# Two hidden-activation buffer sets for the expert FFN of every row, with the Vector schedule of the middle rows reordered to match

A Trainium2 kernel in raw Bass, reviewed for correctness before it was run.

## The reference

~~~python
import numpy as np
import jax
import jax.numpy as jnp
def _softmax(x, axis=-1):
    return jax.nn.softmax(x, axis=axis)
def _gelu(x):
    return jax.nn.gelu(x, approximate=True)
def _silu(x):
    return jax.nn.silu(x)
def _sigmoid(x):
    return jax.nn.sigmoid(x)
def _layernorm(x, axis=-1, eps=1e-05):
    m = jnp.mean(x, axis=axis, keepdims=True)
    v = jnp.var(x, axis=axis, keepdims=True)
    return (x - m) / jnp.sqrt(v + eps)
def _scatter_add(tgt, idx, src, axis=0):
    return tgt.at[idx].add(src)
def _segment_sum(src, seg, n):
    return jax.ops.segment_sum(src, seg, n)
kernel_name = 'mk_macaron_d1_jaxref_r4_38c966'
def setup_inputs(seed: int=0):
    np.random.seed(seed)
    _w = jnp.asarray
    def _L0_attn_setup():
        import jax, jax.numpy as jnp
        import numpy as np
        NUM_HEADS = 16
        CHUNK = 64
        RMS_EPS = 1.1920928955078125e-07
        def _forward(x, w_in, w_out):
            B, S, D = x.shape
            H, hd, C = (NUM_HEADS, D // NUM_HEADS, CHUNK)
            proj = x @ w_in.T
            q, k, v, a, g = jnp.split(proj, 5, axis=-1)
            rs = lambda t: t.reshape(B, S, H, hd)
            q, k, v, a, g = map(rs, (q, k, v, a, g))
            q = q * jax.lax.rsqrt(jnp.mean(q * q, axis=-1, keepdims=True) + RMS_EPS)
            k = jnp.tanh(k)
            a = jnp.clip(jax.nn.sigmoid(a + 2.0), 0.6, 0.9995)
            u = k * v
            NC = S // C
            a_r = a.reshape(B, NC, C, H, hd).transpose(1, 0, 2, 3, 4)
            u_r = u.reshape(B, NC, C, H, hd).transpose(1, 0, 2, 3, 4)
            def step(state, au):
                a_c, u_c = au
                prefix = jnp.cumprod(a_c, axis=1)
                acc = jnp.cumsum(u_c / jnp.maximum(prefix, 1e-06), axis=1)
                states = prefix * (state[:, None] + acc)
                return (states[:, -1], states)
            state0 = jnp.zeros((B, H, hd), dtype=jnp.float32)
            _, mem = jax.lax.scan(step, state0, (a_r, u_r))
            memory = mem.transpose(1, 0, 2, 3, 4).reshape(B, S, H, hd)
            gate = jax.nn.sigmoid(g)
            y = gate * (q * memory) + (1.0 - gate) * v
            return y.reshape(B, S, D) @ w_out.T
        key = jax.random.key(seed)
        k1, k2, k3 = jax.random.split(key, 3)
        B, S, D = (2, 1024, 512)
        x = jax.random.normal(k1, (B, S, D), dtype=jnp.float32)
        w_in = jax.random.normal(k2, (5 * D, D), dtype=jnp.float32) * 0.02
        w_out = jax.random.normal(k3, (D, D), dtype=jnp.float32) * 0.02
        return {'x': x, 'w_in': w_in, 'w_out': w_out}
    _L0_attn_in = _L0_attn_setup()
    def _L0_ffn_setup():
        import jax, jax.numpy as jnp
        import numpy as np
        B, S, D, E, TOPK, H = (8, 512, 512, 8, 2, 16)
        DH = D // H
        FH = D // H
        ROUTE_LEN = 512
        key = jax.random.key(seed)
        ks = jax.random.split(key, 8)
        s = 0.02
        return {'x': jax.random.normal(ks[0], (B, S, D), jnp.float32), 'switch_w': jax.random.normal(ks[1], (E, D * ROUTE_LEN), jnp.float32) * s, 'switch_b': jnp.zeros((E,), jnp.float32), 'w1': jax.random.normal(ks[2], (E, FH, DH), jnp.float32) * s, 'b1': jnp.zeros((E, FH), jnp.float32), 'w2': jax.random.normal(ks[3], (E, DH, FH), jnp.float32) * s, 'b2': jnp.zeros((E, DH), jnp.float32), 'w3': jax.random.normal(ks[4], (D, D), jnp.float32) * s, 'b3': jnp.zeros((D,), jnp.float32)}
    _L0_ffn_in = _L0_ffn_setup()
    _d = {'L0_attn_x': _L0_attn_in['x'], 'L0_attn_w_in': _L0_attn_in['w_in'], 'L0_attn_w_out': _L0_attn_in['w_out'], 'L0_ffn_switch_w': _L0_ffn_in['switch_w'], 'L0_ffn_switch_b': _L0_ffn_in['switch_b'], 'L0_ffn_w1': _L0_ffn_in['w1'], 'L0_ffn_b1': _L0_ffn_in['b1'], 'L0_ffn_w2': _L0_ffn_in['w2'], 'L0_ffn_b2': _L0_ffn_in['b2'], 'L0_ffn_w3': _L0_ffn_in['w3'], 'L0_ffn_b3': _L0_ffn_in['b3']}
    _x0 = _d['L0_attn_x']
    _d['L0_attn_x'] = jax.random.normal(jax.random.fold_in(jax.random.key(seed), 1), (4, 512, 512), dtype=_x0.dtype)
    del _x0
    return _d
def reference(L0_attn_x, L0_attn_w_in, L0_attn_w_out, L0_ffn_switch_w, L0_ffn_switch_b, L0_ffn_w1, L0_ffn_b1, L0_ffn_w2, L0_ffn_b2, L0_ffn_w3, L0_ffn_b3):
    def _L0_attn_ref(x, w_in, w_out):
        import jax, jax.numpy as jnp
        import numpy as np
        NUM_HEADS = 16
        CHUNK = 64
        RMS_EPS = 1.1920928955078125e-07
        def _forward(x, w_in, w_out):
            B, S, D = x.shape
            H, hd, C = (NUM_HEADS, D // NUM_HEADS, CHUNK)
            proj = x @ w_in.T
            q, k, v, a, g = jnp.split(proj, 5, axis=-1)
            rs = lambda t: t.reshape(B, S, H, hd)
            q, k, v, a, g = map(rs, (q, k, v, a, g))
            q = q * jax.lax.rsqrt(jnp.mean(q * q, axis=-1, keepdims=True) + RMS_EPS)
            k = jnp.tanh(k)
            a = jnp.clip(jax.nn.sigmoid(a + 2.0), 0.6, 0.9995)
            u = k * v
            NC = S // C
            a_r = a.reshape(B, NC, C, H, hd).transpose(1, 0, 2, 3, 4)
            u_r = u.reshape(B, NC, C, H, hd).transpose(1, 0, 2, 3, 4)
            def step(state, au):
                a_c, u_c = au
                prefix = jnp.cumprod(a_c, axis=1)
                acc = jnp.cumsum(u_c / jnp.maximum(prefix, 1e-06), axis=1)
                states = prefix * (state[:, None] + acc)
                return (states[:, -1], states)
            state0 = jnp.zeros((B, H, hd), dtype=jnp.float32)
            _, mem = jax.lax.scan(step, state0, (a_r, u_r))
            memory = mem.transpose(1, 0, 2, 3, 4).reshape(B, S, H, hd)
            gate = jax.nn.sigmoid(g)
            y = gate * (q * memory) + (1.0 - gate) * v
            return y.reshape(B, S, D) @ w_out.T
        return _forward(x, w_in, w_out)
    def _L0_ffn_ref(x, switch_w, switch_b, w1, b1, w2, b2, w3, b3):
        import jax, jax.numpy as jnp
        import numpy as np
        B, S, D, E, TOPK, H = (8, 512, 512, 8, 2, 16)
        DH = D // H
        FH = D // H
        ROUTE_LEN = 512
        b, s, d = x.shape
        x0 = x[:, :ROUTE_LEN].reshape(b, -1)
        logits = x0 @ switch_w.T + switch_b
        probs = jax.nn.softmax(logits, axis=-1)
        gate, top_idx = jax.lax.top_k(probs, TOPK)
        xh = x.reshape(b, s, H, DH).transpose(0, 2, 1, 3)
        w1s, b1s = (w1[top_idx], b1[top_idx])
        w2s, b2s = (w2[top_idx], b2[top_idx])
        h = jnp.einsum('bhsd,bkfd->bkhsf', xh, w1s) + b1s[:, :, None, None, :]
        h = jax.nn.gelu(h, approximate=False)
        o = jnp.einsum('bkhsf,bkdf->bkhsd', h, w2s) + b2s[:, :, None, None, :]
        o = (o * gate[:, :, None, None, None]).sum(axis=1)
        o = o.transpose(0, 2, 1, 3).reshape(b, s, d)
        out = x + o
        return out @ w3.T + b3
    x = L0_attn_x
    x = x + 0.5 * _L0_ffn_ref(_layernorm(x, axis=-1), L0_ffn_switch_w, L0_ffn_switch_b, L0_ffn_w1, L0_ffn_b1, L0_ffn_w2, L0_ffn_b2, L0_ffn_w3, L0_ffn_b3)
    x = x + _L0_attn_ref(_layernorm(x, axis=-1), L0_attn_w_in, L0_attn_w_out)
    x = x + 0.5 * _L0_ffn_ref(_layernorm(x, axis=-1), L0_ffn_switch_w, L0_ffn_switch_b, L0_ffn_w1, L0_ffn_b1, L0_ffn_w2, L0_ffn_b2, L0_ffn_w3, L0_ffn_b3)
    return x
_drawn_inputs = setup_inputs
def setup_inputs(seed=0):
    import zlib
    import numpy as np
    out = dict(_drawn_inputs(seed))
    spreads = {'L0_ffn_switch_b': (0.0, 0.1),
     'L0_ffn_b1': (0.0, 0.8),
     'L0_ffn_b2': (0.0, 0.1),
     'L0_ffn_b3': (0.0, 0.1)}
    factors = {'L0_ffn_w1': 8.0, 'L0_ffn_w2': 8.0}
    for name, (base, spread) in spreads.items():
        noise = np.random.default_rng([zlib.crc32(name.encode()), seed]).standard_normal(out[name].shape)
        drawn = base * np.exp(spread * noise) if base else spread * noise
        out[name] = jnp.asarray(drawn.astype(out[name].dtype))
    for name, factor in factors.items():
        out[name] = (out[name] * factor).astype(out[name].dtype)
    return out
~~~

## The kernel before

This version passed the check below.

Parts that the change does not touch are left out, as marked.

~~~python
from contextlib import ExitStack
import concourse.bass as bass
from concourse import mybir
P = 128
ALU = mybir.AluOpType
ACT = mybir.ActivationFunctionType
AX = mybir.AxisListType
F32 = mybir.dt.float32
F32R = mybir.dt.float32r
BF16 = mybir.dt.bfloat16
B, S, D = 4, 512, 512
NT = S // P
KC = D // P
E, TOPK = 8, 2
HD = 32
HPC = P // HD
CHUNK = 64
ROLES = 5
GUARD = 1e-6
LN_EPS = 1e-5
RMS_EPS = 1.1920928955078125e-07
A_MIN, A_MAX = 0.6, 0.9995
LEAST = 1.2e-38
FB = HD + 1
RT = 4
RC = HD // RT
TABLES = D + 2 * FB * E + 2 * E
PAIR = 2
HALF = PAIR * HD
RAW_SLOT = (2, 0, 1, 1)
JOB_Q, JOB_A, JOB_V, JOB_K, JOB_G = range(ROLES)
IN_JOBS = ROLES * KC
H_JOBS = TOPK * KC
class Steps:
    def __init__(self, eng, sem):
        self.eng, self.sem, self.base, self.n = eng, sem, 0, 0
    def mark(self, ins):
        self.n += 1
        ins.then_inc(self.sem, 1)
        return self.base + self.n
    def wait(self, value):
        self.eng.wait_ge(self.sem, value)
    def do(self, ins):
        self.wait(self.mark(ins))
def macaron_kernel(nc, x, w_in, w_out, switch_w, tables_in, w3, out):
    x2_dram = nc.dram_tensor("x2_dram", (B, S, D), F32).ap()
    with ExitStack() as ctx:
        def sb(name, shape, dt=F32, into=ctx):
            return into.enter_context(nc.sbuf_tensor(name, shape, dt))
        def sem(name):
            return ctx.enter_context(nc.semaphore(name))
        with ExitStack() as region:
            route_w = sb("route_w", [P, NT, D // HD, E, HD], into=region)
        with ExitStack() as region:
            z_hi1 = sb("z_hi1", [P, KC, S], F32R, into=region)
            z_lo1 = sb("z_lo1", [P, KC, S], F32R, into=region)
            xa1 = sb("xa1", [P, NT, D], into=region)
            xt_hi1 = sb("xt_hi1", [P, KC, S], F32R, into=region)
            xt_lo1 = sb("xt_lo1", [P, KC, S], F32R, into=region)
            hf1 = sb("hf1", [P, TOPK, S], into=region)
            h_hi1 = sb("h_hi1", [P, TOPK, S], F32R, into=region)
            h_lo1 = sb("h_lo1", [P, TOPK, S], F32R, into=region)
        win_hi = sb("win_hi", [P, KC, ROLES, KC, P], F32R)
        win_lo = sb("win_lo", [P, KC, ROLES, KC, P], BF16)
        gt = sb("gt", [P, S])
        starts = sb("starts", [P, S])
        w3_hi = sb("w3_hi", [P, KC, D], F32R)
        with ExitStack() as region:
            x_chunk2 = sb("x_chunk2", [P, B, D], into=region)
        with ExitStack() as region:
            w3_raw = sb("w3_raw", [P, KC, D], into=region)
        w3_lo = sb("w3_lo", [P, KC, D], F32R)
        wo_hi = sb("wo_hi", [P, KC, D], F32R)
        with ExitStack() as region:
            x_chunk3 = sb("x_chunk3", [P, B, D], into=region)
        with ExitStack() as region:
            wo_raw = sb("wo_raw", [P, KC, D], into=region)
        wo_lo = sb("wo_lo", [P, KC, D], F32R)
        xa = sb("xa", [P, NT, D])
        x1 = sb("x1", [P, NT, D])
        xnw = sb("xnw", [P, NT * D])
        with ExitStack() as region:
            xnr = sb("xnr", [P, NT * D], into=region)
        z_lo = sb("z_lo", [P, KC, S], F32R)
        with ExitStack() as region:
            xh = sb("xh", [P, KC, S], F32R, into=region)
            xl = sb("xl", [P, KC, S], F32R, into=region)
            xbf = sb("xbf", [P, KC, S], BF16, into=region)
            prod = sb("prod", [P, TOPK, FB, E], into=region)
            w_diag = sb("w_diag", [P, TOPK, PAIR, HD], into=region)
            sb("diag_pad", [P, P], into=region)
            sb("gv_pad", [P, S], into=region)
            sb("r1_pad", [P, 2048 - TOPK * FB * E - TOPK * P - S], into=region)
            pref = sb("pref", [P, S], into=region)
            kt = sb("kt", [P, S], into=region)
# ... lines 96 to 102 left out
        xt_lo = sb("xt_lo", [P, KC, S], F32R)
        hf = sb("hf", [P, TOPK, S])
        h_hi = sb("h_hi", [P, TOPK, S], F32R)
        h_lo = sb("h_lo", [P, TOPK, S], F32R)
        z_hi = sb("z_hi", [P, KC, S], F32R)
        with ExitStack() as region:
            raw = sb("raw", [P, 3, ROLES * KC * P], into=region)
        with ExitStack() as region:
            prod_late = sb("prod_late", [P, TOPK, FB, E], into=region)
            w_diag_late = sb("w_diag_late", [P, TOPK, PAIR, HD], into=region)
            set1 = [sb("w1_sel1", [P, TOPK, HD], into=region), sb("w2_sel1", [P, FB], into=region),
                    sb("w1_hi1", [P, P], F32R, into=region), sb("w1_lo1", [P, P], F32R, into=region),
                    sb("w2_hi1", [P, 3, HALF], F32R, into=region), sb("w2_lo1", [P, 3, HALF], F32R, into=region)]
        y_hi = sb("y_hi", [P, KC, S], F32R)
        y_lo = sb("y_lo", [P, KC, S], F32R)
        x1p = sb("x1p", [P, NT, D])
        with ExitStack() as region:
            xn_0 = sb("xn_0", [P, NT * D], into=region)
# ... lines 121 to 138 left out
        pair_of = sb("pair_of", [P, PAIR])
        set0 = [sb("w1_sel0", [P, TOPK, HD]), sb("w2_sel0", [P, FB]),
                sb("w1_hi0", [P, P], F32R), sb("w1_lo0", [P, P], F32R),
                sb("w2_hi0", [P, 3, HALF], F32R), sb("w2_lo0", [P, 3, HALF], F32R)]
# ... lines 143 to 149 left out
        neg_half = sb("neg_half", [P, NT * HPC])
        ms = sb("ms", [P, NT * HPC])
        rs = sb("rs", [P, NT * HPC])
        two = sb("two", [P, 1])
        rms_eps = sb("rms_eps", [P, 1])
        table_out = sb("table_out", [P, 1])
        part = sb("part", [P, E])
        lmix = sb("lmix", [P, B, E])
        lg = sb("lg", [P, B, E])
        probs = sb("probs", [P, B, E])
        eq = sb("eq", [P, B, E])
        ahead = sb("ahead", [P, E, E])
        half_of = sb("half_of", [P, 1])
        red = sb("red", [P, B])
        fence = sb("fence", [P, 1])
        place = sb("place", [P, B, E])
        pick_g = sb("pick_g", [P, B, E])
        gate_p = sb("gate_p", [P, B])
        b2_col = sb("b2_col", [P, B])
        b2_row = sb("b2_row", [P, 1])
        def weights(of):
            return dict(sel=of[0:2], w1_hi=of[2], w1_lo=of[3], w2_hi=of[4], w2_lo=of[5])
        ffn0 = dict(weights(set0), z_hi=z_hi, z_lo=z_lo, xt_hi=xt_hi,
                    xt_lo=xt_lo, prod=prod, w_diag=w_diag)
        late0 = dict(ffn0, prod=prod_late, w_diag=w_diag_late)
        late1 = dict(weights(set1), z_hi=z_hi1, z_lo=z_lo1, xt_hi=xt_hi1,
                     xt_lo=xt_lo1, prod=prod_late, w_diag=w_diag_late)
        hid0 = (hf, h_hi, h_lo)
        hid1 = (hf1, h_hi1, h_lo1)
        first_chunk = [xa, x1p, x_chunk2, x_chunk3]
        def is_late(f):
            return isinstance(f, int) and f >= B
        def ffn_set(f):
            return (late1 if f % 2 else late0) if is_late(f) else ffn0
        def ffn_input(f):
            if isinstance(f, int) and f > B:
                return ((xa1, s_xa1, 16), (x1p, s_xa2, 16), (xa, s_xa, 16 * (B + 1)))[f - B - 1]
            if isinstance(f, int) and f == 0:
                return xa, s_x0, NT - 1
            return xa, s_xa, 16 * f
        def is_first(f):
            return isinstance(f, int) and f == 0
        def hid_bufs(f):
            return 2 if is_late(f) or is_first(f) else 1
        def hid_set(f, c):
            return hid1 if hid_bufs(f) == 2 and c % 2 else hid0
        banks = [ctx.enter_context(nc.psum_tensor(f"bank{i}", [P, 512], F32)) for i in range(8)]
        in_bank = banks[0:4]
        t_bank = banks[4:6]
        o_bank = banks[6:8]
        x_bank = t_bank + in_bank[0:2]
        h_bank = in_bank[2:4]
        s_small = sem("s_small")
        s_b3l = sem("s_b3l")
        s_xr = [sem(f"s_xr{i}") for i in range(2)]
        s_xc = [sem(f"s_xc{t}") for t in range(NT)]
        s_x0 = sem("s_x0")
        SW_PARTS = [1, 1, 4, 4]
        s_sw = [[sem(f"s_sw{t}_{i}") for i in range(parts)] for t, parts in enumerate(SW_PARTS)]
        s_swl = sem("s_swl")
        s_xa = sem("s_xa")
        s_xa1 = sem("s_xa1")
        s_xa2 = sem("s_xa2")
        s_raw = [sem(f"s_raw{i}") for i in range(6)]
        s_x2 = sem("s_x2")
        s_out = [sem(f"s_out{t}") for t in range(NT)]
        s_pc = sem("s_pc")
        s_b3 = sem("s_b3")
        s_w3h = sem("s_w3h")
        s_woh = sem("s_woh")
        s_whi = sem("s_whi")
        s_wlo = sem("s_wlo")
        s_w3l = sem("s_w3l")
        s_wol = sem("s_wol")
        s_rv = sem("s_rv")
        s_rp = sem("s_rp")
        s_rn = sem("s_rn")
        s_rs2 = sem("s_rs2")
        s_rna = sem("s_rna")
        s_rm = sem("s_rm")
        s_mix = sem("s_mix")
        s_lg = sem("s_lg")
        s_sh = sem("s_sh")
        s_exp = sem("s_exp")
        s_sel = [sem("s_sel1"), sem("s_sel2")]
        s_b1 = sem("s_b1")
        s_xn = sem("s_xn")
        s_xb = sem("s_xb")
# ... lines 238 to 242 left out
        s_hh = sem("s_hh")
        s_hl = sem("s_hl")
        s_ob = sem("s_ob")
        s_obf = sem("s_obf")
        s_zh = sem("s_zh")
# ... lines 248 to 272 left out
        FIRST = ["O0", "O1", "O2", "O3", "W0", "W1", "W2", "W3"]
        ROW = ["A0", "A1", "O0", "O1", "O2", "A2", "O3", "W0", "W1", "W2", "W3", "A3"]
        ROW_OUT = ["A0", "A1", "A2", "W0", "W1", "W2", "W3", "A3"]
# ... lines 276 to 289 left out
        def b2_of(f):
            if isinstance(f, int):
                return b2_col[:, f % B:f % B + 1]
            return b2_row[:]
        def job_ffn(f, name):
            if is_late(f):
                return job_late(f, name)
            return job_first(name) if isinstance(f, int) and f == 0 else job_row(f - 1, name)
# ... lines 298 to 302 left out
        EVENTS = [(0, t, 0, B) for t in range(NT)]
        EVENTS += [(1, t, 0, B - 1) for t in range(NT)]
        EVENTS += [(1, t, B - 1, B) for t in range(NT)]
        FEW, LAST = NT, 2 * NT
# ... lines 307 to 313 left out
        LATE_PIECES = []
# ... lines 315 to 322 left out
        def _(sp):
            def row_of(src, f):
                return src[f].rearrange("(t p) d -> p t d", p=P)
            def chunk_load(src, t, rows):
                dst = xa if t % 2 == 0 else x1p
                sp.dma_start(dst[:, 0:rows], src[0:rows, t * P:(t + 1) * P, :].rearrange("b p d -> p b d")
                             ).then_inc(s_xr[t % 2], 16)
# ... lines 330 to 356 left out
            sp.dma_start(raw[:, 1, :], w_in[3]).then_inc(s_raw[5], 16)
            def store_x2(b, t, src, job):
                sp.wait_ge(s_obf, job + 1)
                sp.dma_start(x2_dram[b, t * P:(t + 1) * P, :], src[:, t, :]).then_inc(s_x2, 16)
            with sp.Fori(0, B - 1) as b:
                sp.wait_ge(s_obf, b * len(ROW) + row_base)
                sp.dma_start(xa[:], row_of(x, b + 1)).then_inc(s_xa, 16)
                for t in range(NT):
                    store_x2(b, t, x1p, job_row(b, f"A{t}"))
            sp.wait_ge(s_x2, 16 * NT * (B - 1))
            sp.wait_ge(s_obf, last_base)
# ... lines 368 to 395 left out
            sp.wait_ge(s_rna, 2)
            sp.dma_start(x1p[:], row_of(x2_dram, 2)).then_inc(s_xa2, 16)
            for f in range(B, 2 * B):
                for t in range(NT):
                    sp.wait_ge(s_obf, job_late(f, f"W{t}") + 1)
                    sp.dma_start(out[f - B, t * P:(t + 1) * P, :], x1[:, t, :]).then_inc(s_out[t], 16)
                if f == B:
                    sp.wait_ge(s_x2, 16 * NT * B)
# ... lines 404 to 407 left out
        def _(pe):
# ... lines 409 to 459 left out
            def hidden(f, c, after_row):
# ... lines 461 to 465 left out
                for k in range(PAIR):
                    if after_row is not None and c == 0:
                        pe.wait_ge(s_ina, IN_JOBS * after_row + 19 + k)
                    elif not (isinstance(f, int) and f == 0 and c == 0):
                        pe.wait_ge(s_gelu, H_JOBS * f + PAIR * (c - 1) + k + 1)
                half = [slice(k * HALF, (k + 1) * HALF) for k in range(PAIR)]
                dst = [h_bank[k][:] for k in range(PAIR)]
# ... lines 473 to 479 left out
            def experts_out(f, c):
# ... lines 481 to 484 left out
                for k in range(PAIR):
                    pe.wait_ge(s_hl, H_JOBS * f + PAIR * c + k + 1)
                    out_cols = slice(HALF, 3 * HALF) if k == 0 else slice(0, 2 * HALF)
                    mm = mm3(pe, x_bank[c][:], use["w2_hi"][:].rearrange("p j c -> p (j c)")[:, out_cols],
                             use["w2_lo"][:].rearrange("p j c -> p (j c)")[:, out_cols], hi[:, k, :],
                             lo[:, k, :], False, k == PAIR - 1, True)
                mm.then_inc(s_ob, 1)
            def project(t, bank, a_hi, a_lo, w_hi, w_lo, chunks=range(KC), chunk_wait=lambda k: None):
                tok = slice(t * P, (t + 1) * P)
                for k in chunks:
# ... lines 495 to 497 left out
                if chunks[-1] == KC - 1:
                    mm.then_inc(s_ob, 1)
            def w3_tile(f, t, bank, free):
                use = ffn_set(f)
                def z_ready(k):
                    if t == 0:
                        pe.wait_ge(s_obf, job_ffn(f, f"O{k}") + 1)
                if free is not None:
                    pe.wait_ge(s_obf, free + 1)
# ... lines 507 to 515 left out
            def t2(b, t):
                if t == 0:
                    pe.wait_ge(s_gelu, H_JOBS * (b + 1))
                pe.wait_ge(s_xn1, NT * b + t + 1)
                for c in range(KC):
# ... lines 521 to 542 left out
            IN_HEAD = (JOB_Q, JOB_A)
# ... lines 544 to 653 left out
            logits(0)
            hidden(0, 0, None)
            hidden(0, 1, None)
            for c in range(KC):
                experts_out(0, c)
                if c < 2:
                    hidden(0, c + 2, None)
            pe.wait_ge(s_w3h, 1)
            pe.wait_ge(s_w3l, 1)
            for t in range(NT):
                if t == 3:
                    t2(0, 0)
                w3_tile(0, t, out_bank(f"W{t}"), job_first(f"W{t - 2}") if t >= 2 else None)
            for t in range(1, NT - 1):
                t2(0, t)
# ... lines 669 to 676 left out
            for t, chunks in ((0, most_k), (1, most_k), (2, most_k), (0, last_k), (1, last_k),
                              (3, most_k), (2, last_k), (3, last_k)):
                if chunks is most_k:
                    if t < 2:
                        pe.wait_ge(s_obf, last_base)
                    else:
                        pe.wait_ge(s_mse if t == 2 else s_qn, KC * B)
                elif t == 0:
                    pe.wait_ge(s_yh, KC * B)
                    pe.wait_ge(s_yl, KC * B)
                out_tile(B - 1, t, last_bank[t], chunks)
            route(1)
            logits(1)
            hidden(B, 0, B - 1)
            hidden(B, 1, B - 1)
            for f in range(B, 2 * B):
                for c in range(KC):
                    if f > B:
                        w3_late(f - 1, c)
                    experts_out(f, c)
                    if c == 0 and f > B:
                        t1(f, KC - 1, None, True)
                    if c >= 1 and f + 1 < 2 * B:
                        t1(f + 1, c - 1, None, True)
                    if c < 2:
                        hidden(f, c + 2, None)
                    elif f + 1 < 2 * B:
                        hidden(f + 1, c - 2, None)
            for t in range(NT):
                w3_late(2 * B - 1, t)
        @block.scalar
        def _(act):
            def load_table(func):
                act.activation(table_out[:], two[:], func)
            def route_exp(phase):
                act.wait_ge(s_sh, phase + 1)
                act.activation(probs[:], lg[:], ACT.Exp).then_inc(s_exp, 1)
            def t1_out(f, c):
                use = ffn_set(f)
                act.wait_ge(s_t1, KC * f + c + 1)
                act.activation(use["xt_hi"][:, c, :], x_bank[c][:], ACT.Copy).then_inc(s_t1e, 1)
            def gelu(f, c):
                if c == 0:
                    act.wait_ge(s_b1, f + 1)
                for k in range(TOPK):
                    act.wait_ge(s_h, H_JOBS * f + TOPK * c + k + 1)
                    if not (is_first(f) and c < 2):
                        act.wait_ge(s_hl, H_JOBS * f + TOPK * (c - hid_bufs(f)) + k + 1)
                    act.activation(hid_set(f, c)[0][:, k, :], h_bank[k][:], ACT.Gelu,
                                   bias=ffn_set(f)["sel"][1][:, HD:FB]).then_inc(s_gelu, 1)
            def hidden_hi(f, c, read_job):
                src, hi, _ = hid_set(f, c)
                if read_job is not None:
                    act.wait_ge(s_ob, read_job + 1)
                for k in range(TOPK):
                    act.wait_ge(s_gelu, H_JOBS * f + TOPK * c + k + 1)
                    act.activation(hi[:, k, :], src[:, k, :], ACT.Copy).then_inc(s_hh, 1)
            def second_hi(f, c):
                src, hi, _ = hid_set(f, c)
                if c == 0:
                    act.wait_ge(s_sel[1], f + 1)
                elif c >= hid_bufs(f):
                    act.wait_ge(s_ob, job_ffn(f, f"O{c - hid_bufs(f)}") + 1)
                act.wait_ge(s_gelu, H_JOBS * f + TOPK * c + TOPK)
                act.activation(hi[:, 1, :], src[:, 1, :], ACT.Copy).then_inc(s_hh, 1)
            def z_out(f, c):
                act.wait_ge(s_ob, job_ffn(f, f"O{c}") + 1)
                use = ffn_set(f)
                act.activation(use["z_hi"][:, c, :], x_bank[c][:], ACT.Identity,
                               bias=b2_of(f)).then_inc(s_zh, 1)
            def ffn(f, begun):
                t1_out(f, 0)
                load_table(ACT.Gelu)
                t1_out(f, 1)
                begun()
                t1_out(f, 2)
                gelu(f, 0)
                second_hi(f, 0)
                t1_out(f, 3)
                gelu(f, 1)
                second_hi(f, 1)
                for c in range(KC):
                    z_out(f, c)
                    if c < 2:
                        gelu(f, c + 2)
                        second_hi(f, c + 2)
            def t2_out(b):
                for t in range(NT):
                    act.wait_ge(s_t2, NT * b + t + 1)
                    src = in_bank[t][:].rearrange("p (c s) -> p c s", c=KC)
                    cols = slice(t * P, (t + 1) * P)
                    act.activation(xh[:, :, cols], src, ACT.Copy).then_inc(s_t2h, 1)
                    act.activation(xbf[:, :, cols], src, ACT.Copy).then_inc(s_t2a, 1)
            def y_out(b, c):
                act.wait_ge(s_y, KC * b + c + 1)
                act.activation(y_hi[:, c, :], yt[:], ACT.Copy).then_inc(s_yh, 1)
            def group(b, c):
                def bank(r):
                    act.wait_ge(s_in, IN_JOBS * b + ROLES * c + r + 1)
                    return in_bank[(ROLES * c + r) % 4][:]
                src = bank(JOB_Q)
                if c >= 1:
                    act.wait_ge(s_ms, KC * b + c)
                act.activation(q_sq[:], src, ACT.Square).then_inc(s_sq, 1)
                if c >= 1:
# ... lines 782 to 801 left out
                act.activation(gt[:], src, ACT.Sigmoid).then_inc(s_ina, 1)
            def attention(b, between=lambda c: None):
                for c in range(KC):
                    group(b, c)
# ... lines 806 to 859 left out
            def route_norm(t):
                act.wait_ge(s_rs2, t + 1)
                for b in range(B - 1):
                    dst = xn_of[1][t][:].rearrange("p (d b c) -> p d b c", b=B, c=RC)[:, :, b, :]
                    src = (xa if t % 2 == 0 else x1p)[:, b, :].rearrange("p (d c) -> p d c", c=RC)
                    ins = act.activation(dst, src, ACT.Identity, scale=rstd[:, b, t:t + 1], bias=shift[:, b, t:t + 1])
                ins.then_inc(s_rna, 1)
            def row_norm(f, row, dst):
# ... lines 868 to 873 left out
                for t in range(NT):
                    act.activation(dst[:, t * D:(t + 1) * D], src[:, t, :], ACT.Identity,
                                   scale=rstd[:, row, t:t + 1], bias=shift[:, row, t:t + 1]).then_inc(s_xn, 1)
            attention(B - 1, lambda c: route_norm(c) if c == 2 else None)
            y_out(B - 1, KC - 1)
            route_norm(NT - 1)
# ... lines 880 to 886 left out
            for c in range(2):
                gelu(B, c)
                hidden_hi(B, c, None)
            for f in range(B, 2 * B):
                for c in range(KC):
# ... lines 892 to 896 left out
                    if c < 2:
                        gelu(f, c + 2)
                        hidden_hi(f, c + 2, job_late(f, f"O{c}"))
                    elif f + 1 < 2 * B:
                        gelu(f + 1, c - 2)
                        hidden_hi(f + 1, c - 2, job_late(f, f"O{c}"))
# ... lines 903 to 1000 left out
        def _(ve):
# ... lines 1002 to 1017 left out
            def route_var(n, m):
# ... lines 1019 to 1023 left out
                if FEW <= n < LAST:
                    ve.tensor_scalar(neg_mu[:, lo:hi, t], mv[:, lo:hi, t, 0], -1.0, None, ALU.mult)
                ve.tensor_scalar(mv[:, lo:hi, t, 1], mv[:, lo:hi, t, 1], LN_EPS, None, ALU.add).then_inc(s_rv, 1)
            def route_norm(n):
                phase, t, lo, hi = EVENTS[n]
# ... lines 1029 to 1064 left out
            def gate(phase):
# ... lines 1066 to 1078 left out
                own.wait(m)
            def select(row, f, n, gates=lambda: None):
                use = ffn_set(f)
                w_diag = use["w_diag"]
                if n == 0:
# ... lines 1084 to 1091 left out
                    own.wait(m)
                    for k in range(TOPK):
                        m = own.mark(ve.tensor_tensor(
                            w_diag[:, k], out[:, k, :].unsqueeze(1).to_broadcast([P, PAIR, HD]),
# ... lines 1096 to 1099 left out
                else:
# ... lines 1101 to 1107 left out
                    own.do(ve.scalar_tensor_tensor(
                        out=w_diag[:, 0], in0=out[:, 0:HD].unsqueeze(1).to_broadcast([P, PAIR, HD]),
                        scalar=gate_p[:, bass.ds(row, 1)], in1=pair_of[:].unsqueeze(2).to_broadcast([P, PAIR, HD]),
                        op0=ALU.mult, op1=ALU.mult))
                    if is_late(f):
                        ve.wait_ge(s_pad, 2)
                    full = w_diag[:, 0].rearrange("p j c -> p (j c)")
# ... lines 1115 to 1120 left out
            def normalise(f, row):
                src, *loaded = ffn_input(f)
                ve.wait_ge(*loaded)
                for t in range(NT):
                    ve.tensor_scalar(xnw[:, t * D:(t + 1) * D], src[:, t, :], mv[:, bass.ds(row, 1), t, 0],
                                     rstd[:, bass.ds(row, 1), t], ALU.subtract, ALU.mult).then_inc(s_xn, 1)
            def split_hidden(f, c, read_job):
                src, hi, lo = hid_set(f, c)
                for k in range(TOPK):
                    ve.wait_ge(s_gelu, H_JOBS * f + TOPK * c + k + 1)
                    if k == 0 and read_job is not None:
                        ve.wait_ge(s_ob, read_job + 1)
                    if k == 1:
                        ve.wait_ge(s_hh, KC * f + c + 1)
                    else:
                        own.do(ve.tensor_copy(hi[:, k, :], src[:, k, :]))
                    ve.tensor_tensor(lo[:, k, :], src[:, k, :], hi[:, k, :], ALU.subtract).then_inc(s_hl, 1)
            def hidden_lo(f, c):
                src, hi, lo = hid_set(f, c)
                for k in range(TOPK):
                    ve.wait_ge(s_hh, H_JOBS * (f - B) + TOPK * c + KC * B + k + 1)
                    ve.tensor_tensor(lo[:, k, :], src[:, k, :], hi[:, k, :], ALU.subtract).then_inc(s_hl, 1)
            def xt_split(f, c):
                ve.wait_ge(s_t1e, KC * f + c + 1)
# ... lines 1145 to 1147 left out
            def z_split(f, c, bank):
                use = ffn_set(f)
                ve.wait_ge(s_zh, KC * f + c + 1)
                ve.scalar_tensor_tensor(out=use["z_lo"][:, c, :], in0=bank[:], scalar=b2_of(f),
                                        in1=use["z_hi"][:, c, :], op0=ALU.add, op1=ALU.subtract).then_inc(s_obf, 1)
            def w3_add(f, t, job, bank):
                ve.wait_ge(s_xb, NT * f + t + 1)
                ve.wait_ge(s_ob, job + 1)
                ve.tensor_tensor(x1[:, t, :], bank[:], ffn_input(f)[0][:, t, :],
                                 ALU.add).then_inc(s_obf, 1)
            def norm1(f, t):
                ve.wait_ge(s_p1, NT * f + t + 1)
                ve.tensor_scalar(xnw[:, t * D:(t + 1) * D], x1[:, t, :], mv1[:, t, 0:1], rstd1[:, t:t + 1],
                                 ALU.subtract, ALU.mult).then_inc(s_xn1, 1)
            def w3_norm(f, t, job, bank):
                first = isinstance(f, int) and f == 0
                if t == NT - 1:
                    t2_lo(f, 0)
                    if first:
                        norm1(f, t - 1)
                w3_add(f, t, job, bank)
                ve.wait_ge(s_obf, job + 1)
                m = own.mark(ve.bn_stats(stats[:, t, :], x1[:, t, :]))
                own.wait(m)
                if 1 <= t < NT - 1:
# ... lines 1173 to 1175 left out
                own.do(ve.bn_aggr(mv1[:, t, :], stats[:, t, :]))
                ve.tensor_scalar(mv1[:, t, 1:2], mv1[:, t, 1:2], LN_EPS, None, ALU.add).then_inc(s_v1, 1)
                if t == NT - 1:
                    if first:
# ... lines 1180 to 1183 left out
                    for u in range(2 if first else 1, NT):
                        t2_lo(f, u)
            def out_add(t, job, bank, src, dst):
                ve.wait_ge(s_ob, job + 1)
                ve.tensor_tensor(dst[:, t, :], src[:, t, :], bank[:], ALU.add).then_inc(s_obf, 1)
            def t2_lo(b, t):
                ve.wait_ge(s_t2a, NT * b + t + 1)
                cols = slice(t * P, (t + 1) * P)
                ve.tensor_tensor(xl[:, :, cols], in_bank[t][:].rearrange("p (c s) -> p c s", c=KC),
                                 xh[:, :, cols], ALU.subtract).then_inc(s_t2v, 1)
            def group(b, c, gap=lambda c: None):
                job = IN_JOBS * b + ROLES * c
                ve.wait_ge(s_ina, job + JOB_A + 1)
                own.do(ve.tensor_scalar(decay[:], decay[:], A_MIN, A_MAX, ALU.max, ALU.min))
                first = decay[:].rearrange("p (n s) -> p n s", s=CHUNK)[:, :, 0:1]
                own.do(ve.tensor_scalar(starts[:].rearrange("p (n s) -> p n s", s=CHUNK)[:, :, 0:1], first,
                                        1.0 / GUARD, None, ALU.mult))
                pref_done = own.mark(ve.tensor_tensor_scan(pref[:], decay[:], starts[:], 0.0, ALU.mult, ALU.max))
                gap(c)
                ve.wait_ge(s_rst, KC * b + c + 1)
                ve.tensor_tensor(qt[:], qt[:], t_bank[1][:], ALU.mult).then_inc(s_qn, 1)
                ve.wait_ge(s_ina, job + JOB_K + 1)
                own.do(ve.tensor_tensor(kt[:], kt[:], vt[:], ALU.mult))
                own.wait(pref_done)
# ... lines 1208 to 1213 left out
                own.do(ve.tensor_tensor(yt[:], yt[:], vt[:], ALU.subtract))
                ve.wait_ge(s_ina, job + JOB_G + 1)
                own.do(ve.tensor_tensor(yt[:], yt[:], gt[:], ALU.mult))
                ve.tensor_tensor(yt[:], yt[:], vt[:], ALU.add).then_inc(s_y, 1)
# ... lines 1218 to 1220 left out
            def split_in(g):
                ve.wait_ge(s_whi, g + 1)
                ve.tensor_tensor(win_lo[:, g].rearrange("p r k n -> p (r k n)"), raw[:, RAW_SLOT[g], :],
                                 win_hi[:, g].rearrange("p r k n -> p (r k n)"), ALU.subtract).then_inc(s_wlo, 1)
            def attention(b, before, gap=lambda c: None):
                for c in range(KC):
                    group(b, c, gap)
# ... lines 1228 to 1233 left out
                xt_split(0, c)
            ve.wait_ge(s_small, 16)
            ve.wait_ge(s_pc, 1)
            choose(0)
            select(0, 0, 0)
            select(0, 0, 1, lambda: gate(0))
            split_hidden(0, 0, None)
            split_hidden(0, 1, None)
            ve.wait_ge(s_w3h, 1)
            ve.scalar_tensor_tensor(out=w3_lo[:], in0=w3_raw[:], scalar=0.5, in1=w3_hi[:], op0=ALU.mult,
                                    op1=ALU.subtract).then_inc(s_w3l, 1)
            for c in range(KC):
                if c < 2:
                    split_hidden(0, c + 2, job_first(f"O{c}"))
                z_split(0, c, x_bank[c])
            split_in(0)
            for t in range(NT):
                job = job_first(f"W{t}")
                w3_norm(0, t, job, out_bank(f"W{t}"))
            split_in(1)
            split_in(2)
            own.do(ve.memset(starts[:], 0.0))
            def row(b, weights=False):
                def before(c):
                    if weights and c == 0:
                        split_in(3)
                    if weights and c == 1:
                        ve.wait_ge(s_woh, 1)
                        ve.tensor_tensor(wo_lo[:], wo_raw[:], wo_hi[:], ALU.subtract).then_inc(s_wol, 1)
                    if c == 0:
                        select(b + 1, b + 1, 0)
                        select(b + 1, b + 1, 1)
                    if c == 1:
                        normalise(b + 1, b + 1)
                    if c == KC - 1:
                        xt_split(b + 1, 0)
                attention(b, before)
                xt_split(b + 1, 1)
                for name in ROW:
                    job, n = job_row(b, name), int(name[1])
                    bank = row_bank(name)
                    if name[0] == "O":
                        if n < KC - 1:
                            split_hidden(b + 1, n + 1, job)
                        if n == 0:
                            xt_split(b + 1, 3)
                        z_split(b + 1, n, bank)
                        if n == 1:
                            own.do(ve.tensor_copy(x1p[:, NT - 1, :], x1[:, NT - 1, :]))
                    elif name[0] == "W":
                        w3_norm(b + 1, n, job, bank)
                    elif n < NT - 1:
                        out_add(n, job, bank, x1, x1p)
                        if n == 0:
                            split_hidden(b + 1, 0, None)
                        if n == 1:
                            xt_split(b + 1, 2)
                    else:
                        out_add(n, job, bank, x1p, x1p)
            row(0, True)
            base = own.base + own.n
            with ve.Fori(1, B - 1) as b:
                own.base, own.n = base + (b - 1) * VE_ROW_STEPS, 0
                row(b)
                assert own.n == VE_ROW_STEPS, own.n
            own.base, own.n = base + (B - 2) * VE_ROW_STEPS, 0
            def within(c):
                if c < NT - 1:
                    route_var(FEW + c, route_stats(FEW + c))
            def behind(c):
                if c < 2:
                    route_norm(FEW + c)
                elif c == 2:
                    route_var(FEW + NT - 1, route_stats(FEW + NT - 1))
            attention(B - 1, behind, within)
            for t in range(NT):
                out_add(t, job_last(f"A{t}"), last_bank[t], x1, x1)
                ve.wait_ge(s_obf, job_last(f"A{t}") + 1)
                m = route_stats(LAST + t)
                if t >= 1:
                    route_norm(LAST + t - 1)
                route_var(LAST + t, m)
            route_norm(LAST + NT - 1)
            for c in range(KC):
                xt_split(B, c)
            choose(1)
            select(0, B, 0)
            select(0, B, 1, lambda: gate(1))
            hidden_lo(B, 0)
            hidden_lo(B, 1)
            for f in range(B, 2 * B):
                for c in range(KC):
                    if f > B:
                        if f > B + 1:
                            ve.wait_ge(s_out[c], 16 * (f - B - 1))
                        elif c == 0:
                            ve.wait_ge(s_x2, 16 * NT * B)
                        w3_add(f - 1, c, job_late(f - 1, f"W{c}"), out_bank(f"W{c}"))
                    if f + 1 < 2 * B and c in (1, 2):
                        select(f + 1 - B, f + 1, c - 1)
# ... lines 1334 to 1341 left out
                    if c < 2:
                        hidden_lo(f, c + 2)
                    elif f + 1 < 2 * B:
                        hidden_lo(f + 1, c - 2)
            for t in range(NT):
                ve.wait_ge(s_out[t], 16 * (B - 1))
                w3_add(2 * B - 1, t, job_late(2 * B - 1, f"W{t}"), out_bank(f"W{t}"))
VE_ROW_STEPS = 56
def kernel(**inputs):
# ... lines 1351 to 1355 left out
    tables = np.concatenate([
        np.tile(a["b3"], (P, 1)),
        np.tile(a["w1"].transpose(2, 1, 0).reshape(HD, HD * E), (HPC, 1)), np.zeros((P, E), np.float32),
        np.tile(a["w2"].transpose(2, 1, 0).reshape(HD, HD * E), (HPC, 1)), np.tile(a["b1"].T, (HPC, 1)),
        np.tile(a["b2"].T, (HPC, 1)),
        np.tile(a["switch_b"], (P, 1))], axis=1)
# ... lines 1362 to 1371 left out
    for name, arr in arrays.items():
        arr = np.ascontiguousarray(arr)
        feed[f"in_{name}"] = arr
        args.append(nc.dram_tensor(f"in_{name}", arr.shape, mybir.dt.from_np(arr.dtype), kind="ExternalInput").ap())
    args.append(nc.dram_tensor("out_0", (B, S, D), F32, kind="ExternalOutput").ap())
# ... lines 1377 to 1380 left out
~~~

## The change

The first and the late FFNs already alternate between two sets of hidden buffers (`hid0`, `hid1`), while the middle rows used only one. The change makes every FFN alternate by chunk parity, so Gelu and the hi/lo split of chunk c+1 can run while the second expert matmul still reads chunk c. The waits in `gelu` and `second_hi` now look two chunks back through `HID = 2`. The Vector engine's row splits hidden chunks 0 and 1 during A0 and A1, and chunks 2 and 3 during O0 and O1, with the xt splits moved earlier to feed them.

~~~diff
--- before.py
+++ after.py
@@ -30,8 +30,9 @@
 RAW_SLOT = (2, 0, 1, 1)
 JOB_Q, JOB_A, JOB_V, JOB_K, JOB_G = range(ROLES)
 IN_JOBS = ROLES * KC
 H_JOBS = TOPK * KC
+HID = 2
 class Steps:
     def __init__(self, eng, sem):
         self.eng, self.sem, self.base, self.n = eng, sem, 0, 0
     def mark(self, ins):
@@ -188,12 +189,10 @@
                 return xa, s_x0, NT - 1
             return xa, s_xa, 16 * f
         def is_first(f):
             return isinstance(f, int) and f == 0
-        def hid_bufs(f):
-            return 2 if is_late(f) or is_first(f) else 1
         def hid_set(f, c):
-            return hid1 if hid_bufs(f) == 2 and c % 2 else hid0
+            return hid1 if c % 2 else hid0
         banks = [ctx.enter_context(nc.psum_tensor(f"bank{i}", [P, 512], F32)) for i in range(8)]
         in_bank = banks[0:4]
         t_bank = banks[4:6]
         o_bank = banks[6:8]
@@ -720,9 +719,9 @@
                     act.wait_ge(s_b1, f + 1)
                 for k in range(TOPK):
                     act.wait_ge(s_h, H_JOBS * f + TOPK * c + k + 1)
                     if not (is_first(f) and c < 2):
-                        act.wait_ge(s_hl, H_JOBS * f + TOPK * (c - hid_bufs(f)) + k + 1)
+                        act.wait_ge(s_hl, H_JOBS * f + TOPK * (c - HID) + k + 1)
                     act.activation(hid_set(f, c)[0][:, k, :], h_bank[k][:], ACT.Gelu,
                                    bias=ffn_set(f)["sel"][1][:, HD:FB]).then_inc(s_gelu, 1)
             def hidden_hi(f, c, read_job):
                 src, hi, _ = hid_set(f, c)
@@ -734,10 +733,10 @@
             def second_hi(f, c):
                 src, hi, _ = hid_set(f, c)
                 if c == 0:
                     act.wait_ge(s_sel[1], f + 1)
-                elif c >= hid_bufs(f):
-                    act.wait_ge(s_ob, job_ffn(f, f"O{c - hid_bufs(f)}") + 1)
+                elif c >= HID:
+                    act.wait_ge(s_ob, job_ffn(f, f"O{c - HID}") + 1)
                 act.wait_ge(s_gelu, H_JOBS * f + TOPK * c + TOPK)
                 act.activation(hi[:, 1, :], src[:, 1, :], ACT.Copy).then_inc(s_hh, 1)
             def z_out(f, c):
                 act.wait_ge(s_ob, job_ffn(f, f"O{c}") + 1)
@@ -1272,23 +1271,23 @@
                 for name in ROW:
                     job, n = job_row(b, name), int(name[1])
                     bank = row_bank(name)
                     if name[0] == "O":
-                        if n < KC - 1:
-                            split_hidden(b + 1, n + 1, job)
                         if n == 0:
                             xt_split(b + 1, 3)
+                        if n + HID < KC:
+                            split_hidden(b + 1, n + HID, job)
                         z_split(b + 1, n, bank)
                         if n == 1:
                             own.do(ve.tensor_copy(x1p[:, NT - 1, :], x1[:, NT - 1, :]))
                     elif name[0] == "W":
                         w3_norm(b + 1, n, job, bank)
                     elif n < NT - 1:
-                        out_add(n, job, bank, x1, x1p)
-                        if n == 0:
-                            split_hidden(b + 1, 0, None)
                         if n == 1:
                             xt_split(b + 1, 2)
+                        out_add(n, job, bank, x1, x1p)
+                        if n < HID:
+                            split_hidden(b + 1, n, None)
                     else:
                         out_add(n, job, bank, x1p, x1p)
             row(0, True)
             base = own.base + own.n
~~~

## The check

The check is the build for the chip, then a run in the instruction-level simulator with its race detector on. The run must end, and the outputs must be finite and agree with the reference within bounds. The ways it can end:

A. it passes
B. a data race: two accesses to the same memory (SBUF, PSUM or DRAM) that nothing orders, a PSUM bank conflict among them
C. a semaphore race: a wait that different increments can meet, or an increment or clear that is not ordered with a wait and can change what the wait sees
D. deadlock or hang: instructions wait on each other for ever, whether the build finds the cycle, the simulator stops, or the run times out
E. NaN or inf turns up in an output or on the way
F. wrong values: finite, but they differ from the reference by more than the check allows
G. a read of memory that was never written or still holds another tile's data, or an access out of bounds
H. the build refuses the kernel: no space, an operand or instruction that the hardware rules do not allow, or a check of the builder such as low-precision accumulation
I. the chip stops the program with an error

## The review, before the run

**Where `hid1` lives (least trusted).** `hf1`, `h_hi1` and `h_lo1` are allocated in a region that closes before `win_hi`, so later tensors reuse its bytes. The sizes per partition are:
- `z_hi1`, `z_lo1`, `xa1`, `xt_hi1` and `xt_lo1` take 8 KiB each, covering 0–40 KiB.
- `hf1` is at 40–44, `h_hi1` at 44–48 and `h_lo1` at 48–52 KiB.
- `win_hi` holds 4·5·4·128 fp32 values, which is 40 KiB at 0–40.
- `win_lo` holds the same count in bf16, which is 20 KiB at 40–60, or 5 KiB per group `win_lo[:, g]`.

So `hid1` lies on groups 0 and 1 of `win_lo` and on the first two roles of group 2.

In the old code this was safe. `hid1` served f = 0, before `split_in(0)` writes `win_lo`, and f ≥ B, after the last input projection. `hid_bufs` returned 1 for the rows between.

After the change, `return hid1 if c % 2 else hid0` applies to f = 1, 2, 3 as well. In row 0, `gelu(1, 1)` and `gelu(1, 3)` write `hf1`, and the two splits write `h_hi1` and `h_lo1`. The visible code calls `split_in` once per group: 0 to 2 before `row(0, True)`, and 3 inside it. Nothing rebuilds `win_lo`, and row 1's input projection still needs it. The PE body is not shown, but `split_in` produces `win_lo` as the low part of the weights for every attention row.

**What row 1 reads.** The Q, A, V and K roles of group 0 (4 × 1 KiB) are now fp32 Gelu outputs viewed as bf16. Every even column is the low half of an fp32 value, whose bits are close to random mantissa bits. About 1 in 256 such halves has exponent 255, meaning NaN or inf. Each even output column sums over 512 weights, so about two are non-finite, and roughly 86% of those columns fail. Other halves have exponents near 1e38. Q goes into `ACT.Square` and the RMS norm, then through `qt`, `yt` and the output projection. Batch 1 therefore gets NaN, which LayerNorm spreads.

**Does a race show first?** The overwrite looks ordered.
- Row 0's reads of `win_lo` precede `hidden(1, 1)` on PE, and `gelu` waits on `s_h`.
- Before the next projection, PE waits on `s_hl` in `experts_out`. Vector raises `s_hl` after waiting on `s_gelu` and `s_hh`.
- `split_in(3)` writes 55–60 KiB, outside the overlap.

The detector should see ordered accesses to stale contents.

**Hidden-buffer reuse: safe.** `gelu` waits for `H_JOBS * f + TOPK * (c - HID) + k + 1`, the lo split of the chunk that last held that buffer. For c = 0 and 1 this lands on chunks 2 and 3 of f − 1. `second_hi` waits on O(c−2). At c = 1, Scalar has already waited for the previous O3 in `z_out`. The Vector splits of chunks 2 and 3 pass jobs O0 and O1.

**Counts: safe.** Each row still makes four `split_hidden` calls with one `own.do` each, so the assert on `VE_ROW_STEPS` (56) holds. The orders of `s_hl`, `s_obf` and the xt splits are unchanged.

**Deadlock: unlikely.** `xt_split(2)` now precedes `out_add(1)`. Its bank is `in_bank[0]`, whose last projection job precedes those that `hidden` waits for. `split_hidden(1)` at A1 needs `t1_out(3)` and `hidden(1)`, neither of which should need `z_split(0)`. Scalar already runs `gelu(c + 2)` after `z_out(c)`, which fits Vector's order. The hidden PE row loop leaves a small doubt.

**PSUM, dtypes and build: safe.** Banks, shapes and dtypes do not change. No visible use of `hid_bufs` remains. All aliased bytes have been written, so no unwritten read arises.

Chances: A 2%, B 4%, C 1%, D 4%, E 78%, F 7%, G 3%, H 1%, I 0%.

Forecast: E.

## The result

The version read memory that it had not written, or went out of bounds.

~~~text
RuntimeError: Attempt to read data for sbuf tensor win_lo (id: 16) accessed memory that's potentially conflicting with
  - hf1 (line 50, 
~~~

## The repair

A later version passed the same check. Against the failing version:

~~~diff
--- before.py
+++ after.py
@@ -73,18 +73,21 @@
         w3_lo = sb("w3_lo", [P, KC, D], F32R)
         wo_hi = sb("wo_hi", [P, KC, D], F32R)
         with ExitStack() as region:
             x_chunk3 = sb("x_chunk3", [P, B, D], into=region)
         with ExitStack() as region:
             wo_raw = sb("wo_raw", [P, KC, D], into=region)
         wo_lo = sb("wo_lo", [P, KC, D], F32R)
         xa = sb("xa", [P, NT, D])
         x1 = sb("x1", [P, NT, D])
+        with ExitStack() as region:
+            h_hi_row = sb("h_hi_row", [P, TOPK, S], F32R, into=region)
+            h_lo_row = sb("h_lo_row", [P, TOPK, S], F32R, into=region)
         xnw = sb("xnw", [P, NT * D])
         with ExitStack() as region:
             xnr = sb("xnr", [P, NT * D], into=region)
         z_lo = sb("z_lo", [P, KC, S], F32R)
         with ExitStack() as region:
             xh = sb("xh", [P, KC, S], F32R, into=region)
             xl = sb("xl", [P, KC, S], F32R, into=region)
             xbf = sb("xbf", [P, KC, S], BF16, into=region)
             prod = sb("prod", [P, TOPK, FB, E], into=region)
@@ -113,18 +116,20 @@
             w_diag_late = sb("w_diag_late", [P, TOPK, PAIR, HD], into=region)
             set1 = [sb("w1_sel1", [P, TOPK, HD], into=region), sb("w2_sel1", [P, FB], into=region),
                     sb("w1_hi1", [P, P], F32R, into=region), sb("w1_lo1", [P, P], F32R, into=region),
                     sb("w2_hi1", [P, 3, HALF], F32R, into=region), sb("w2_lo1", [P, 3, HALF], F32R, into=region)]
         y_hi = sb("y_hi", [P, KC, S], F32R)
         y_lo = sb("y_lo", [P, KC, S], F32R)
         x1p = sb("x1p", [P, NT, D])
         with ExitStack() as region:
             xn_0 = sb("xn_0", [P, NT * D], into=region)
+        with ExitStack() as region:
+            hf_row = sb("hf_row", [P, TOPK, S], into=region)
         decay = sb("decay", [P, S])
         qt = sb("qt", [P, S])
         q_sq = sb("q_sq", [P, S])
         yt = sb("yt", [P, S])
         ident_r = sb("ident_r", [P, P], F32R)
         ident = ident_r[:].bitcast(F32)
         ones = sb("ones", [P, P])
         heads = sb("heads", [P, HD])
         head_of = heads[:, 0:HPC]
@@ -171,33 +176,36 @@
         def weights(of):
             return dict(sel=of[0:2], w1_hi=of[2], w1_lo=of[3], w2_hi=of[4], w2_lo=of[5])
         ffn0 = dict(weights(set0), z_hi=z_hi, z_lo=z_lo, xt_hi=xt_hi,
                     xt_lo=xt_lo, prod=prod, w_diag=w_diag)
         late0 = dict(ffn0, prod=prod_late, w_diag=w_diag_late)
         late1 = dict(weights(set1), z_hi=z_hi1, z_lo=z_lo1, xt_hi=xt_hi1,
                      xt_lo=xt_lo1, prod=prod_late, w_diag=w_diag_late)
         hid0 = (hf, h_hi, h_lo)
         hid1 = (hf1, h_hi1, h_lo1)
+        hid_row = (hf_row, h_hi_row, h_lo_row)
         first_chunk = [xa, x1p, x_chunk2, x_chunk3]
         def is_late(f):
             return isinstance(f, int) and f >= B
         def ffn_set(f):
             return (late1 if f % 2 else late0) if is_late(f) else ffn0
         def ffn_input(f):
             if isinstance(f, int) and f > B:
                 return ((xa1, s_xa1, 16), (x1p, s_xa2, 16), (xa, s_xa, 16 * (B + 1)))[f - B - 1]
             if isinstance(f, int) and f == 0:
                 return xa, s_x0, NT - 1
             return xa, s_xa, 16 * f
         def is_first(f):
             return isinstance(f, int) and f == 0
         def hid_set(f, c):
-            return hid1 if c % 2 else hid0
+            if c % 2 == 0:
+                return hid0
+            return hid1 if is_first(f) or is_late(f) else hid_row
         banks = [ctx.enter_context(nc.psum_tensor(f"bank{i}", [P, 512], F32)) for i in range(8)]
         in_bank = banks[0:4]
         t_bank = banks[4:6]
         o_bank = banks[6:8]
         x_bank = t_bank + in_bank[0:2]
         h_bank = in_bank[2:4]
         s_small = sem("s_small")
         s_b3l = sem("s_b3l")
         s_xr = [sem(f"s_xr{i}") for i in range(2)]
~~~

## Which parts matter

Each of these was run through the same check:

- only the part of the repair at lines 82 to 82 (from `xnw = sb("xnw", [P, NT * D])`) of the failing version: read memory that it had not written, or went out of bounds, as before
- only the part of the repair at lines 122 to 122 (from `decay = sb("decay", [P, S])`) of the failing version: read memory that it had not written, or went out of bounds, as before
- the repair without its part at lines 194 to 194 (from `return hid1 if c % 2 else hid0`) of the failing version: read memory that it had not written, or went out of bounds, as before

## Why

**The fault.** `hf1`, `h_hi1` and `h_lo1` own no memory of their own. They sit in an `ExitStack` region that closes before `win_hi` and `win_lo` are allocated, so later tensors reuse the same bytes.

Per partition, counted from the start of that region:
- `z_hi1`, `z_lo1`, `xa1`, `xt_hi1` and `xt_lo1` take 8 KiB each and fill 0–40 KiB.
- `hf1` is at 40–44 KiB, `h_hi1` at 44–48 and `h_lo1` at 48–52.
- `win_hi` takes 40 KiB (0–40). `win_lo`, in bf16, takes 20 KiB (40–60).

So `hf1` covers the Q, A, V and K roles of group 0 of `win_lo`. The other two cover the rest of group 0, all of group 1 and two roles of group 2.

**Order of events.**
- `split_in(0)`, `split_in(1)` and `split_in(2)` fill those groups of `win_lo` before `row(0, True)`. No visible line fills them again.
- `row(0, True)` runs the FFN f = 1. With `return hid1 if c % 2 else hid0`, `gelu(1, 1)` writes `hf1` over the start of `win_lo`.
- The attention of rows 1, 2 and 3 still needs `win_lo`. A later read meets bytes that now belong to `hf1`, and the simulator refuses it: "Attempt to read data for sbuf tensor win_lo (id: 16) accessed memory that's potentially conflicting with - hf1".

Before the change, `hid_bufs` returned 1 for the middle rows. `hid1` then served only f = 0, whose hidden work precedes `split_in(0)`, and f >= B, after the last input projection.

**What the repair does.** `hid_set` now returns `hid_row` for odd chunks of the middle rows, and `hid1` only when `is_first(f) or is_late(f)`. With the allocations in place but this line left as it was, the check failed as before. Either group of allocations alone also failed as before. Writing to other memory is therefore what matters, and the `hid_set` line decides it.

That line needs the `hid_row` tuple, and the tuple needs the three new tensors. All three are overlays too:
- `h_hi_row` and `h_lo_row` (4 KiB each) lie on `xnw` (8 KiB).
- `hf_row` (4 KiB) lies on `decay` and `qt` (2 KiB each).

The visible code supports the first overlay. In `ffn`, Scalar runs `t1_out(f, 3)` before `gelu(f, 1)`, so all four chunks' transposes are done before Vector can pass the `s_gelu` wait and write `h_hi_row`. `xnw` is next written by `norm1`, after the W tiles have begun. `decay` and `qt` appear to be scratch that each group writes anew, but the lines that fill them are left out.

This cures the fault and does not merely silence the check, because the hidden buffers of the middle rows no longer lie on `win_lo`. The repaired version passed, race detector and values included.

**What has no part in it.** `HID`, the waits two chunks back in `gelu` and `second_hi`, and the Vector reordering in `row` all stay in the passing version.

**Not settled.** The message is cut off after "line 50, ", so it does not show the engine, the trip or any further tensors. Part of PE's body is left out, so the exact first read is an inference. Whether another place for the new tensors would pass was not run. The version before the change passed, so returning to one buffer set for the middle rows, together with its waits and Vector order, is another cure, at the cost of the alternation.

## On a chip

It would do harm on a chip: Gelu outputs would be read as the bf16 low parts of the input weights in every attention row after row 0, giving wrong values and quite possibly NaN. This rests on the allocation order and the `split_in` calls in the code, and on PE, whose projection lines are partly left out, reading `win_lo` in every row; it was not run on a chip.

## The review in hindsight

The review named the cause exactly: `hid1` lies on `win_lo`, the new `hid_set` writes it in the middle rows, and nothing rebuilds the weights. It nevertheless chose E at 78% and gave G 3%.

The step that went wrong is "All aliased bytes have been written, so no unwritten read arises." It treated G as covering only memory that was never written. G also covers a read of memory that "still holds another tile's data", which is what a read of `win_lo` after a write of `hf1` is.

The sentence "Nothing rebuilds `win_lo`, and row 1's input projection still needs it", which stands ahead of the NaN estimate, already pointed to G. The simulator tracks which tensor last owned the bytes and stops at the read, before a product is formed from those bytes. "The detector should see ordered accesses to stale contents" considered only the race detector and not that ownership check. The estimate that 86% of the even columns fail was never put to the test, since the run stopped earlier.

The clearances of the reuse waits, counts, deadlock and build agree with the repaired version, which keeps those lines and passes.

## What to carry to other kernels

When a buffer gains a new user, look up where it is allocated. If it lives in a region that closes early, list every tensor laid over it and check that each has its last read before the new write, or is filled again before its next read. An overlay that is safe in the first and last phases of a kernel can be live in the middle ones, so a selector such as `hid_set` must be checked per phase. Semaphores that order such accesses are still needed, but they do not bring the old contents back: here the simulator refused the read of `win_lo` bytes that now belonged to another tensor, before any wrong value appeared.
